# A change to a kernel

A Trainium2 kernel in raw Bass. Each change is traced through the code before it is run; then its result is given, and at the end why.

## The inputs

From the reference program:

~~~python
kernel_name = 'mk_adj_preln_d1_adj_r2_a1190a'
_drawn_inputs = setup_inputs
def setup_inputs(seed: int=0):
    np.random.seed(seed)
    _w = jnp.asarray
    def _rec_inputs():
        import jax
        import jax.numpy as jnp
        _gk = jax.random.key(seed)
        x = -0.0005207 + 1.001 * jax.random.normal(jax.random.fold_in(_gk, 1), (4096, 128), jnp.float32)
        _a = jax.random.bernoulli(jax.random.fold_in(_gk, 2), 0.00195312, (4096, 4096))
        _a = jnp.logical_or(_a, jnp.eye(4096, dtype=bool))
        _af = _a.astype(jnp.float32)
        _af = _af * jax.random.uniform(jax.random.fold_in(_gk, 3), (4096, 4096), jnp.float32, 0.05, 1)
        adj = _af
        return (x, adj)
    x, adj = _rec_inputs()
    def _L0_gnn_setup():
        import jax, jax.numpy as jnp
        import numpy as np
        D_IN = 128
        D_ATTN = 64
        STEPS = 2
        TOP_P = 0.9
        TAU = 1.0
        LN_EPS = 1e-05
        N_NODES = 4096
        def _top_p_attention(X, W1, W2, W3):
            q = X @ W1.T @ W2.T
            k = X @ W3.T
            logits = q @ k.T / TAU
            probs = jax.nn.softmax(logits, axis=-1)
            idx = jnp.argsort(-probs, axis=-1)
            sp = jnp.take_along_axis(probs, idx, axis=-1)
            cs = jnp.cumsum(sp, axis=-1)
            keep_sorted = cs - sp < TOP_P
            rows = jnp.arange(probs.shape[0])[:, None]
            mask = jnp.zeros(probs.shape, dtype=bool).at[rows, idx].set(keep_sorted)
            A = probs * mask
            return A / jnp.maximum(A.sum(-1, keepdims=True), 1e-12)
        key = jax.random.key(seed)
        ks = jax.random.split(key, 8)
        N, d, da, steps = (N_NODES, D_IN, D_ATTN, STEPS)
        X = jax.random.normal(ks[0], (N, d), dtype=jnp.float32)
        S = jax.random.uniform(ks[1], (N, N), dtype=jnp.float32)
        W1 = jax.random.normal(ks[2], (da, d), dtype=jnp.float32) / np.sqrt(d)
        W2 = jax.random.normal(ks[3], (da, da), dtype=jnp.float32) / np.sqrt(da)
        W3 = jax.random.normal(ks[4], (da, d), dtype=jnp.float32) / np.sqrt(d)
        U1 = jax.random.normal(ks[5], (steps, d, d), dtype=jnp.float32) / np.sqrt(d)
        U2 = jax.random.normal(ks[6], (steps, d, d), dtype=jnp.float32) / np.sqrt(d)
        ln_g = jnp.ones((d,), dtype=jnp.float32)
        ln_b = jnp.zeros((d,), dtype=jnp.float32)
        return {'X': X, 'S': S, 'W1': W1, 'W2': W2, 'W3': W3, 'U1': U1, 'U2': U2, 'ln_g': ln_g, 'ln_b': ln_b}
    _L0_gnn_all = _L0_gnn_setup()
    _L0_gnn_in = {k: v for k, v in _L0_gnn_all.items() if k in ('W1', 'W2', 'W3', 'U1', 'U2', 'ln_g', 'ln_b')}
    del _L0_gnn_all
    return {'x': x, 'adj': adj, 'L0_gnn_W1': _L0_gnn_in['W1'], 'L0_gnn_W2': _L0_gnn_in['W2'], 'L0_gnn_W3': _L0_gnn_in['W3'], 'L0_gnn_U1': _L0_gnn_in['U1'], 'L0_gnn_U2': _L0_gnn_in['U2'], 'L0_gnn_ln_g': _L0_gnn_in['ln_g'], 'L0_gnn_ln_b': _L0_gnn_in['ln_b']}
def setup_inputs(seed=0):
    import zlib
    import numpy as np
    out = dict(_drawn_inputs(seed))
    spreads = {'L0_gnn_ln_g': (1.0, 0.2), 'L0_gnn_ln_b': (0.0, 0.1)}
    factors = {}
    for name, (base, spread) in spreads.items():
        noise = np.random.default_rng([zlib.crc32(name.encode()), seed]).standard_normal(out[name].shape)
        drawn = base * np.exp(spread * noise) if base else spread * noise
        out[name] = jnp.asarray(drawn.astype(out[name].dtype))
    for name, factor in factors.items():
        out[name] = (out[name] * factor).astype(out[name].dtype)
    return out
~~~

## The kernel

This version passes the check below. Parts that the changes do not touch are left out, as marked.

~~~python
# ... lines 1 to 3 stand in the diff
F32 = mybir.dt.float32
BF16 = mybir.dt.bfloat16
I32 = mybir.dt.int32
ALU = mybir.AluOpType
ACT = mybir.ActivationFunctionType
AX = mybir.AxisListType
P = 128
STEPS = 2
TOP_P = 0.9
# ... lines 13 to 22 stand in the diff
    NB = N // BANK
    JC = 4
    AB = 4
    AC = NT // JC
    FILLS = NB + (PAIRS - 1) * (2 * NB + 2) + NB + 2
    xa_dram = nc.dram_tensor("xa_next", [N, D], F32, kind="Internal").ap()
    xf_dram = nc.dram_tensor("xf_next", [N, D], F32, kind="Internal").ap()
    z_dram = nc.dram_tensor("z_sum", [N, D], F32, kind="Internal").ap()
    def tiled(ap):
        return ap.rearrange("(t p) d -> p t d", p=P)
    with ExitStack() as ctx:
        def sb(name, shape, dt=F32):
            return ctx.enter_context(nc.sbuf_tensor(name, shape, dt))
        def sem(name):
            return ctx.enter_context(nc.semaphore(name))
        ps_logits = ctx.enter_context(nc.psum_tensor("ps_logits", [P, 2, CHUNK], F32))
        ps_turn = ctx.enter_context(nc.psum_tensor("ps_turn", [P, 2, BANK], F32))
        ps_att = ctx.enter_context(nc.psum_tensor("ps_att", [P, BANK], F32))
        ps_adj = ctx.enter_context(nc.psum_tensor("ps_adj", [P, BANK], F32))
        xa = sb("xa", [P, NT, D])
        xf = sb("xf", [P, NT, D])
        logits = sb("logits", [P, N])
        probs = sb("probs", [P, 2, N])
# ... lines 46 to 49 left out
        k_ba = sb("k_ba", [P, N], BF16)
        k_ca = sb("k_ca", [P, N], BF16)
        adj_buf = sb("adj_buf", [P, AB, JC, 2 * P])
        row_acc = sb("row_acc", [P, 4, 2 * P])
        x_pair = sb("x_pair", [P, 2, D])
# ... lines 55 to 80 stand in the diff
        loaded_x = sem("loaded_x")
        loaded_w = sem("loaded_w")
        normed = sem("normed")
        squared = sem("squared")
        consts = sem("consts")
# ... lines 86 to 93 left out
        logits_ready = sem("logits_ready")
        logits_taken = sem("logits_taken")
# ... lines 96 to 101 stand in the diff
        att_copied = sem("att_copied")
        adj_done = sem("adj_done")
        adj_copied = sem("adj_copied")
        adj_loaded = [sem(f"adj_loaded{c}") for c in range(AB)]
        adj_used = sem("adj_used")
        adj_summed = sem("adj_summed")
        rows_done = sem("rows_done")
        row_inv_ready = sem("row_inv_ready")
        x_pair_ready = sem("x_pair_ready")
        fin_ready = sem("fin_ready")
        z_ready = sem("z_ready")
        z_base_loaded = sem("z_base_loaded")
# ... lines 114 to 116 left out
        dve_seq = sem("dve_seq")
        pool_seq = sem("pool_seq")
# ... lines 119 to 125 left out
        def pairs(eng, body):
            body(0)
            with eng.Fori(1, PAIRS - 1) as p:
                body(p)
            body(PAIRS - 1)
        def is_first(p):
# ... lines 132 to 137 stand in the diff
        @block.sync
        def _(sp):
            sp.dma_start(xa[:], tiled(x)).then_inc(loaded_x, 16)
            sp.dma_start(eye_sb[:], eye).then_inc(loaded_w, 16)
            sp.dma_start(w1_sb[:], w1).then_inc(loaded_w, 16)
# ... lines 143 to 153 stand in the diff
                sp.to_reg(p * (2 * P) * 4)
                n = AC * (PAIRS * step + p)
                for c in chunks:
                    src = adj_t[c * JC * P:(c + 1) * JC * P, bass.ts(p, 2 * P)].rearrange("(j q) i -> q j i", q=P)
                    if not (step == 0 and is_first(p) and c < AB):
                        sp.wait_ge(adj_used, n - AB + c + 1)
# ... lines 160 to 164 left out
            def rows(ap, p):
                return tiled(ap)[:, bass.ts(p, 2), :]
            def store(step, p):
                sp.to_reg(p * 2 * P * D * 4)
                sp.wait_ge(z_ready, PAIRS * step + p + 1)
                sp.dma_start(rows(z_dram, p), z_pair[:]).then_inc(stored, 16)
                if step == 0:
                    sp.dma_start(rows(xa_dram, p), fin[:, 0, :, D:2 * D]).then_inc(stored, 16)
                    sp.dma_start(rows(xf_dram, p), fin[:, 1, :, D:2 * D]).then_inc(stored, 16)
            def load_base(p):
# ... lines 175 to 181 stand in the diff
                        load_base(p - 1)
                    if not is_last(p):
                        load_adj(step, p + 1)
                    if not is_first(p):
# ... lines 186 to 200 left out
            sp.wait_ge(step_done, 4)
            sp.dma_start(xa[:], tiled(z_dram)).then_inc(final_loaded, 16)
            sp.dma_start(xf[:], tiled(x)).then_inc(final_loaded, 16)
            sp.wait_ge(final_ready, 1)
            sp.dma_start(tiled(out), xf[:]).then_inc(out_stored, 16)
# ... lines 206 to 212 stand in the diff
            def build_qk(step):
                for g in range(NB):
# ... lines 215 to 223 left out
                    for j in range(BANK // P):
                        mm = pe.transpose(ps_turn[:, g % 2, j * P:(j + 1) * P], xa[:, 4 * g + j, :], eye_sb[:])
                    mm.then_inc(xt_ready, 1)
                    pe.wait_ge(xt_copied, n + 1)
                    if n >= 1:
                        pe.wait_ge(qk_split, n)
# ... lines 230 to 237 stand in the diff
                    for b in range(2):
                        dst = ps_logits[:, c % 2, b * BANK:(b + 1) * BANK]
                        cols = slice((2 * c + b) * BANK, (2 * c + b + 1) * BANK)
                        for m, (q, k) in enumerate(((q_ab, k_ab), (q_ab, k_ba), (q_ac, k_ca))):
                            mm = pe.matmul(dst, q[:, bass.ts(t, P)], k[:, cols], start=(m == 0), stop=(m == 2))
                    mm.then_inc(logits_ready, 1)
            def turn(step, t, par, base):
                pe.wait_ge(masked, NT * step + t + 1)
                for f in range(NB):
                    if not (isinstance(base, int) and base + f < 2):
                        pe.wait_ge(turn_free, base + f - 1)
                    for j in range(BANK // P):
                        blk = BANK // P * f + j
# ... lines 251 to 264 stand in the diff
            def adj_product(step, p, chunks):
                n = PAIRS * step + p
                for c in chunks:
                    if c == 0 and not (isinstance(n, int) and n == 0):
                        pe.wait_ge(adj_copied, n)
                    pe.wait_ge(adj_loaded[c % AB], (n * (AC // AB) + c // AB + 1) * 16)
                    for j in range(JC):
                        mm = pe.matmul(ps_adj[:, 0:2 * P], xf[:, JC * c + j, :], adj_buf[:, c % AB, j, :],
                                       start=(c == 0 and j == 0), stop=False, skip_group_check=True)
                    mm.then_inc(adj_used, 1)
                if chunks[-1] == AC - 1:
                    pe.wait_ge(x_pair_ready, n + 1)
                    for tile in range(2):
                        mm = pe.matmul(ps_adj[:, tile * P:(tile + 1) * P], x_pair[:, tile, :], eye_sb[:], start=False,
                                       stop=(tile == 1), skip_group_check=True)
                    mm.then_inc(adj_done, 1)
            def finish(step, p, base):
                n = PAIRS * step + p
                width = 2 * D if step == 0 else D
                for b, (src, ready) in enumerate(((att_t, att_copied), (adj_out_t, adj_copied))):
                    pe.wait_ge(ready, n + 1)
# ... lines 286 to 300 stand in the diff
                logits_of(step, 0)
                def body(p):
                    logits_of(step, 2 * p + 1)
# ... lines 304 to 320 stand in the diff
        @block.scalar
        def _(act):
            act.wait_ge(squared, 1)
            act.activation(logits[:], xa[:].rearrange("p t d -> p (t d)"), ACT.Square).then_inc(squared, 1)
# ... lines 325 to 328 left out
            def build_qk(step):
                for g in range(NB):
# ... lines 331 to 338 left out
                    for w in range(2):
                        act.activation(part[w][0], ps_logits[:, w, 0:BANK], ACT.Copy).then_inc(part1_ready, 1)
                    for w in range(2):
                        act.wait_ge(part1_sub, 2 * n + w + 1)
                        act.activation(part[w][1], rest[w], ACT.Copy).then_inc(part1_ready, 1)
# ... lines 344 to 351 stand in the diff
                    act.activation(probs_t[:, 4 * f:4 * f + 4, par * P:(par + 1) * P],
                                   ps_turn[:, f % 2, :].rearrange("p (j i) -> p j i", i=P),
                                   ACT.Copy).then_inc(turn_free, 1)
            def copy_adj(step, p):
                n = PAIRS * step + p
# ... lines 357 to 359 left out
                act.activation(adj_out_t[:], ps_adj[:, 0:2 * P], ACT.Copy).then_inc(adj_copied, 1)
            def fill_of_finish(step, p):
                if isinstance(p, int) and p < 0:
                    return FILLS * step
                return fill_base(step, p + 1) + NB + 2
            def copy_att(step, p):
                n = PAIRS * step + p
                act.wait_ge(att_done, n + 1)
                act.activation(att_t[:], ps_att[:, 0:2 * P], ACT.Copy).then_inc(att_copied, 1)
            def take_finished(step, p, base, b):
                width = 2 * D if step == 0 else D
                act.wait_ge(turn_full, base + b + 1)
                if b == 0:
                    act.wait_ge(masked, NT * step + 2 * p + 2)
                    if not (step == 0 and isinstance(p, int) and p == 0):
                        act.wait_ge(stored, stored_before(step, p))
                        act.wait_ge(z_ready, PAIRS * step + p)
# ... lines 377 to 379 left out
                for tile in range(2):
                    last = act.activation(fin[:, b, tile, 0:width], ps_turn[:, b, tile * 2 * D:tile * 2 * D + width],
                                          ACT.Copy, scale=inv[:, bass.ds(2 * p + tile, 1)])
                    last.then_inc(fin_ready, 1)
                act.drain().then_inc(turn_free, 1)
            for step in range(STEPS):
# ... lines 386 to 404 stand in the diff
                take_turned(base, 1)
                copy_att(step, PAIRS - 1)
                take_finished(step, PAIRS - 1, base + NB, 0)
                take_finished(step, PAIRS - 1, base + NB, 1)
            act.wait_ge(final_stat, 1)
            act.activation(logits[:], xa[:].rearrange("p t d -> p (t d)"), ACT.Square).then_inc(final_stat, 1)
            act.wait_ge(final_stat, 3)
            act.activation(stat[:, 3, :], stat[:, 2, :], ACT.Sqrt).then_inc(final_stat, 1)
        @block.gpsimd
# ... lines 414 to 426 stand in the diff
                    else:
                        pool.wait_ge(adj_summed, p * AC + c)
                        pool.tensor_tensor(row_acc[:], row_acc[:], adj_buf[:, c % AB], ALU.add)\
# ... lines 430 to 446 stand in the diff
                else:
                    pool.wait_ge(step_loaded, 32)
                def body(p):
                    n = PAIRS * step + p
                    if not (isinstance(n, int) and n == 0):
# ... lines 452 to 461 stand in the diff
                pool.sem_inc(step_done, 1)
        @block.vector
        def _(dve):
            chain = [0]
            def link(ins):
                chain[0] += 1
                ins.then_inc(dve_seq, 1)
                dve.wait_ge(dve_seq, chain[0])
            def restart():
                dve.sem_clear(dve_seq)
                chain[0] = 0
# ... lines 473 to 478 stand in the diff
            dve.wait_ge(squared, 2)
            link(dve.tensor_reduce(stat[:, 0, :], logits[:].rearrange("p (t d) -> p t d", d=D), AX.X, ALU.add))
            dve.tensor_scalar(stat[:, 2, :], stat[:, 0, :], 1.0 / D, LN_EPS, ALU.mult, ALU.add).then_inc(squared, 1)
            dve.wait_ge(squared, 4)
            link(dve.reciprocal(stat[:, 4, :], stat[:, 3, :]))
# ... lines 484 to 488 left out
            def build_qk(step):
                lo, hi = slice(0, DA), slice(DA, 2 * DA)
                for g in range(NB):
# ... lines 492 to 497 left out
                    for w, places in enumerate((((q_ab, 0, 1), (q_ac, 0, 2)),
# ... lines 499 to 501 left out
                        for dst, a, b in places:
                            dve.tensor_copy(dst[lo, cols], part[w][a][lo, :])
                            last = dve.tensor_copy(dst[hi, cols], part[w][b][hi, :])
                            if not (w == 1 and dst is k_ca):
                                link(last)
                            else:
                                last.then_inc(qk_split, 1)
            def take_logits(step, t, par):
                for c in range(NC):
# ... lines 511 to 550 stand in the diff
                def body(p):
                    take_logits(step, 2 * p + 1, 1)
                    search(step, 2 * p, 0)
                    if step == 0 and not is_first(p):
                        invert_rows(p - 1)
                    if not is_last(p):
                        take_logits(step, 2 * p + 2, 0)
                    search(step, 2 * p + 1, 1)
                pairs(dve, body)
                if step == 0:
                    invert_rows(PAIRS - 1)
            dve.wait_ge(final_loaded, 32)
            restart()
            link(dve.tensor_reduce(stat[:, 0, :], xa[:], AX.X, ALU.add))
            link(dve.tensor_scalar(stat[:, 1, :], stat[:, 0, :], 1.0 / D, None, ALU.mult))
            dve.tensor_tensor(xa[:], xa[:], spread(stat[:, 1, :]), ALU.subtract).then_inc(final_stat, 1)
# ... lines 567 to 597 left out
~~~

## The check

Each version is built for the chip and then run in the instruction-level simulator with its race detector on. The run must end, and the outputs must be finite and agree with the reference within bounds. A version can fail by a data race, a semaphore race, a deadlock, NaN or inf, wrong values, a read of memory that it has not written, or a refusal by the build. The simulator fills memory that was never written with NaN and refuses most reads of bytes that still belong to an earlier tile.

## Change 1, to the kernel above

~~~diff
--- before.py
+++ after.py
@@ -1,3 +1,4 @@
+import math
 from contextlib import ExitStack
 import concourse.bass as bass
 from concourse import mybir
@@ -13,10 +14,23 @@
 LN_EPS = 1e-5
 BANK = 512
 BISECTIONS = 42
+ROUND = 4e-6
+EVALS = (1, 2)
+GUESS = ((-14.8658, -0.6017, -0.04, -0.0704, 1.6025),
+         (-12.0063, -0.1983, 0.487, -0.7893, 1.3023))
+SAMPLE = 1024
+AHEAD = 20.0
+AHEAD_AGAIN = 14.0
+SHRINK = 20.0
+FEW = 30.0
+PIECES = 16
+ROUNDS = 7
 def program(nc, x, adj_t, w1, w2_t, w3_t, u1_t, u2_t, ln_g, ln_b, eye, out):
     N, D = x.shape
     DA = w1.shape[0]
     NT = N // P
+    LN2 = math.log(2.0)
+    LOG_NODES = math.log(N / math.sqrt(2 * math.pi))
     PAIRS = NT // 2
     CHUNK = 2 * BANK
     NC = N // CHUNK
@@ -55,26 +69,42 @@
         att_t = sb("att_t", [P, 2 * P])
         adj_out_t = sb("adj_out_t", [P, 2 * P])
         fin = sb("fin", [P, 2, 2, 2 * D])
-        z_base = sb("z_base", [P, 2, D])
+        z_base = fin[:, 0, :, D:2 * D]
         z_pair = sb("z_pair", [P, 2, D])
         eye_sb = sb("eye_sb", [P, P])
         ones = sb("ones", [P, 1])
-        zeros = sb("zeros", [P, 2 * P])
+        zeros = sb("zeros", [P, 1])
         w1_sb = sb("w1_sb", [DA, D])
         w2t_sb = sb("w2t_sb", [DA, DA])
         wq2 = sb("wq2", [D, 2, DA])
         wk2 = sb("wk2", [D, 2, DA])
-        u_eye = sb("u_eye", [D, STEPS, 2, 2 * D])
+        u_eye = sb("u_eye", [D, 2, 2 * D])
+        u_last = sb("u_last", [D, 2, D])
         gain = sb("gain", [P, D])
         shift = sb("shift", [P, D])
         row_inv = sb("row_inv", [P, NT])
         kept_inv = sb("kept_inv", [P, NT])
         chunk_max = sb("chunk_max", [P, NC])
         neg_max = sb("neg_max", [P, 2])
-        total = sb("total", [P, 2])
         stat = sb("stat", [P, 6, NT])
         s = sb("s", [P, 16])
-        sb_junk = sb("junk", [P, N], BF16)
+        below = sb("below", [P, N])
+        sample_out = sb("sample_out", [P, SAMPLE], BF16)
+        small = sb("small", [P, 8 * PIECES])
+        window = sb("window", [P, 8 * ROUNDS])
+        window_sum = sb("window_sum", [P, 8 * ROUNDS])
+        window_tmp = sb("window_tmp", [P, 8 * ROUNDS])
+        bad = sb("bad", [P, 32])
+        bad_t = sb("bad_t", [P, 32])
+        bad_any = sb("bad_any", [P, 8])
+        raw = sb("raw", [P, 2, 4])
+        mass_var = sb("mass_var", [P, 2, 2])
+        logs = sb("logs", [P, 2, 2])
+        expo = sb("expo", [P, 2, 4])
+        point = sb("point", [P, 2, 4])
+        g = sb("g", [P, 2, 16])
+        row_tmp = sb("row_tmp", [P, 2])
+        minus_one = sb("minus_one", [P, 1])
         x_t = probs_t[:, 0:2, :].rearrange("p a b -> p (a b)")
         part = [[probs_t[:, 4 + 4 * w + m, :].bitcast(BF16) for m in range(3)] for w in range(2)]
         rest = [probs_t[:, 12 + 2 * w:14 + 2 * w, :].rearrange("p a b -> p (a b)") for w in range(2)]
@@ -96,6 +126,10 @@
         max_ready = sem("max_ready")
         exp_ready = sem("exp_ready")
         masked = sem("masked")
+        stats_ready = sem("stats_ready")
+        guess_ready = sem("guess_ready")
+        point_ready = sem("point_ready")
+        eval_ready = sem("eval_ready")
         turn_full = sem("turn_full")
         turn_free = sem("turn_free")
         att_done = sem("att_done")
@@ -132,6 +166,10 @@
             return isinstance(p, int) and p == 0
         def is_last(p):
             return isinstance(p, int) and p == PAIRS - 1
+        def guesses(step, t):
+            return (EVALS[0] + 1) * t if step == 0 else (EVALS[0] + 1) * NT + (EVALS[1] + 1) * t
+        def evals(step, t):
+            return 2 * (EVALS[0] * t if step == 0 else EVALS[0] * NT + EVALS[1] * t)
         STORES = 3
         def stored_before(step, p):
             return 16 * (STORES * p if step == 0 else STORES * PAIRS + p)
@@ -143,11 +181,10 @@
             sp.dma_start(w2t_sb[:], w2_t).then_inc(loaded_w, 16)
             for half in range(2):
                 sp.dma_start(wk2[:, half, :], w3_t).then_inc(loaded_w, 16)
-            for step in range(STEPS):
-                sp.dma_start(u_eye[:, step, 0, 0:D], u2_t[step]).then_inc(loaded_w, 16)
-                sp.dma_start(u_eye[:, step, 1, 0:D], u1_t[step]).then_inc(loaded_w, 16)
-                for b in range(2):
-                    sp.dma_start(u_eye[:, step, b, D:2 * D], eye).then_inc(loaded_w, 16)
+            for b, u_t in enumerate((u2_t, u1_t)):
+                sp.dma_start(u_eye[:, b, 0:D], u_t[0]).then_inc(loaded_w, 16)
+                sp.dma_start(u_eye[:, b, D:2 * D], eye).then_inc(loaded_w, 16)
+                sp.dma_start(u_last[:, b, :], u_t[1]).then_inc(loaded_w, 16)
             sp.dma_start(gain[:], ln_g.unsqueeze(0).to_broadcast([P, D])).then_inc(loaded_w, 16)
             sp.dma_start(shift[:], ln_b.unsqueeze(0).to_broadcast([P, D])).then_inc(loaded_w, 16)
             def load_adj(step, p, chunks=range(AC)):
@@ -175,7 +212,7 @@
                 sp.to_reg(p * 2 * P * D * 4)
                 if not is_first(p):
                     sp.wait_ge(z_ready, PAIRS + p)
-                sp.dma_start(z_base[:], rows(z_dram, p)).then_inc(z_base_loaded, 16)
+                sp.dma_start(z_base, rows(z_dram, p)).then_inc(z_base_loaded, 16)
             for step in range(STEPS):
                 def body(p):
                     if step == 1 and not is_first(p):
@@ -206,7 +243,7 @@
             sp.wait_ge(out_stored, 16)
         @block.tensor
         def _(pe):
-            pe.wait_ge(loaded_w, 16 * (7 + 4 * STEPS - 0))
+            pe.wait_ge(loaded_w, 16 * 13)
             for half in range(2):
                 mm = pe.matmul(ps_att[:, half * DA:(half + 1) * DA], w1_sb[:], w2t_sb[:], start=True, stop=True)
             mm.then_inc(wq_ready, 1)
@@ -230,8 +267,8 @@
                     pe.matmul(ps_logits[:, 0, 0:BANK], wq2[:].rearrange("p a b -> p (a b)"), x_t, start=True, stop=True)
                     pe.matmul(ps_logits[:, 1, 0:BANK], wk2[:].rearrange("p a b -> p (a b)"), x_t, start=True,
                               stop=True).then_inc(qk_ready, 1)
-            def logits_of(step, t):
-                for c in range(NC):
+            def logits_of(step, t, chunks=range(NC)):
+                for c in chunks:
                     n = NC * NT * step + NC * t + c
                     if not (isinstance(n, int) and n < 2):
                         pe.wait_ge(logits_taken, n - 1)
@@ -251,14 +288,19 @@
                         mm = pe.transpose(ps_turn[:, f % 2, j * P:(j + 1) * P], probs[:, par, blk * P:(blk + 1) * P],
                                           eye_sb[:])
                     mm.then_inc(turn_full, 1)
+            def row_sums(p):
+                pe.wait_ge(adj_summed, (p + 1) * AC)
+                if not is_first(p):
+                    pe.wait_ge(row_inv_ready, p)
+                for tile in range(2):
+                    for m in range(4):
+                        mm = pe.matmul(ps_att[:, 2 * P + tile:2 * P + tile + 1], row_acc[:, m, tile * P:(tile + 1) * P],
+                                       ones[:], start=(m == 0), stop=(m == 3))
+                mm.then_inc(rows_done, 1)
             def att_product(step, p, turned):
                 pe.wait_ge(turn_free, turned)
                 if not (isinstance(p, int) and step == 0 and p == 0):
                     pe.wait_ge(att_copied, PAIRS * step + p)
-                    if step == 0:
-                        pe.wait_ge(row_inv_ready, p)
-                    elif is_first(p):
-                        pe.wait_ge(row_inv_ready, PAIRS)
                 for j in range(NT):
                     mm = pe.matmul(ps_att[:, 0:2 * P], xa[:, j, :], probs_t[:, j, :], start=(j == 0), stop=(j == NT - 1))
                 mm.then_inc(att_done, 1)
@@ -286,15 +328,8 @@
                     pe.wait_ge(turn_free, base + b - 1)
                     for tile in range(2):
                         mm = pe.matmul(ps_turn[:, b, tile * 2 * D:tile * 2 * D + width], src[:, tile * P:(tile + 1) * P],
-                                       u_eye[:, step, b, 0:width], start=True, stop=True)
+                                       (u_eye if step == 0 else u_last)[:, b, :], start=True, stop=True)
                     mm.then_inc(turn_full, 1)
-                if step == 0:
-                    pe.wait_ge(adj_summed, (p + 1) * AC)
-                    for tile in range(2):
-                        for m in range(4):
-                            mm = pe.matmul(ps_att[:, tile:tile + 1], row_acc[:, m, tile * P:(tile + 1) * P], ones[:],
-                                           start=(m == 0), stop=(m == 3))
-                    mm.then_inc(rows_done, 1)
             for step in range(STEPS):
                 build_qk(step)
                 pe.wait_ge(qk_split, NB * (step + 1))
@@ -304,17 +339,23 @@
                     if not is_first(p):
                         base = fill_base(step, p)
                         turn(step, 2 * p - 1, 1, base)
+                        if step == 0:
+                            row_sums(p - 1)
                         att_product(step, p - 1, base + NB)
                     adj_product(step, p, range(0, AC // 2))
+                    if not is_last(p):
+                        logits_of(step, 2 * p + 2, range(0, 2))
                     if not is_first(p):
                         finish(step, p - 1, base + NB)
                     if not is_last(p):
-                        logits_of(step, 2 * p + 2)
+                        logits_of(step, 2 * p + 2, range(2, NC))
                     turn(step, 2 * p, 0, FILLS * step if is_first(p) else base + NB + 2)
                     adj_product(step, p, range(AC // 2, AC))
                 pairs(pe, body)
                 base = fill_base(step, PAIRS)
                 turn(step, NT - 1, 1, base)
+                if step == 0:
+                    row_sums(PAIRS - 1)
                 att_product(step, PAIRS - 1, base + NB)
                 finish(step, PAIRS - 1, base + NB)
                 pe.drain().then_inc(step_done, 1)
@@ -344,8 +385,31 @@
             def exp_of(step, t, par):
                 n = NT * step + t
                 act.wait_ge(max_ready, n + 1)
+                if not (isinstance(n, int) and n == 0):
+                    act.wait_ge(stats_ready, 2 * n)
+                act.activation(sample_out[:], logits[:, 0:SAMPLE], ACT.Copy, accum_out=raw[:, par, 0:1])\
+                    .then_inc(stats_ready, 1)
+                act.wait_ge(stats_ready, 2 * n + 1)
+                act.activation(sample_out[:], logits[:, 0:SAMPLE], ACT.Square, bias=neg_max[:, par:par + 1],
+                               accum_out=raw[:, par, 1:2]).then_inc(stats_ready, 1)
                 act.activation(probs[:, par, :], logits[:], ACT.Exp, bias=neg_max[:, par:par + 1],
-                               accum_out=total[:, par:par + 1]).then_inc(exp_ready, 1)
+                               accum_out=mass_var[:, par, 0:1]).then_inc(exp_ready, 1)
+            def point_of(step, t, par, m):
+                act.wait_ge(guess_ready, guesses(step, t) + m + 1)
+                act.activation(point[:, par, :], expo[:, par, :], ACT.Exp).then_inc(point_ready, 1)
+            def measure(step, t, par):
+                unused = logits[:, 0:N // 2].bitcast(BF16)
+                for m in range(EVALS[step]):
+                    point_of(step, t, par, m)
+                    act.wait_ge(point_ready, guesses(step, t) + m + 1)
+                    if m == 0:
+                        act.wait_ge(exp_ready, NT * step + t + 1)
+                    for col, func in ((2, ACT.Relu), (3, ACT.Sign)):
+                        written = evals(step, t) + 2 * m + col - 2
+                        if not (isinstance(written, int) and written == 0):
+                            act.wait_ge(eval_ready, written)
+                        act.activation(unused, probs[:, par, :], func, scale=-1.0, bias=point[:, par, 0:1],
+                                       accum_out=raw[:, par, col:col + 1]).then_inc(eval_ready, 1)
             def take_turned(base, par):
                 for f in range(NB):
                     act.wait_ge(turn_full, base + f + 1)
@@ -386,19 +450,26 @@
                 build_qk(step)
                 act.wait_ge(qk_split, NB * (step + 1))
                 exp_of(step, 0, 0)
+                measure(step, 0, 0)
+                point_of(step, 0, 0, EVALS[step])
                 def body(p):
                     if not is_first(p):
                         base = fill_base(step, p)
                         copy_adj(step, p - 1)
                         take_turned(base, 1)
                     exp_of(step, 2 * p + 1, 1)
+                    measure(step, 2 * p + 1, 1)
                     if not is_first(p):
                         copy_att(step, p - 1)
+                    point_of(step, 2 * p + 1, 1, EVALS[step])
+                    if not is_first(p):
                         take_finished(step, p - 1, base + NB, 0)
                         take_finished(step, p - 1, base + NB, 1)
                     take_turned(FILLS * step if is_first(p) else base + NB + 2, 0)
                     if not is_last(p):
                         exp_of(step, 2 * p + 2, 0)
+                        measure(step, 2 * p + 2, 0)
+                        point_of(step, 2 * p + 2, 0, EVALS[step])
                 pairs(act, body)
                 base = fill_base(step, PAIRS)
                 copy_adj(step, PAIRS - 1)
@@ -414,13 +485,14 @@
         def _(pool):
             pool.memset(ones[:], 1.0).then_inc(consts, 1)
             pool.memset(zeros[:], 0.0).then_inc(consts, 1)
-            pool.wait_ge(consts, 2)
-            no_x = zeros[:, 0:D].unsqueeze(1).to_broadcast([P, 2, D])
-            no_row = zeros[:].unsqueeze(1).to_broadcast([P, JC, 2 * P])
-            def sum_rows(p):
-                if not is_first(p):
-                    pool.wait_ge(rows_done, p)
-                for c in range(AC):
+            pool.memset(minus_one[:], -1.0).then_inc(consts, 1)
+            pool.wait_ge(consts, 3)
+            no_x = zeros[:].unsqueeze(2).to_broadcast([P, 2, D])
+            no_row = zeros[:].unsqueeze(2).to_broadcast([P, JC, 2 * P])
+            def sum_rows(p, chunks):
+                for c in chunks:
+                    if c == 0 and not is_first(p):
+                        pool.wait_ge(rows_done, p)
                     pool.wait_ge(adj_loaded[c % AB], (p * (AC // AB) + c // AB + 1) * 16)
                     if c == 0:
                         pool.tensor_tensor(row_acc[:], adj_buf[:, c], no_row, ALU.add).then_inc(adj_summed, 1)
@@ -430,17 +502,114 @@
                             .then_inc(adj_summed, 1)
             def add_z(step, p):
                 n = PAIRS * step + p
+                restart()
                 pool.wait_ge(fin_ready, 4 * (n + 1))
                 if not (step == 0 and isinstance(p, int) and p == 0):
                     pool.wait_ge(stored, stored_before(step, p))
-                pool.tensor_tensor(z_pair[:], fin[:, 0, :, 0:D], fin[:, 1, :, 0:D], ALU.add).then_inc(pool_seq, 1)
-                pool.wait_ge(pool_seq, 1)
+                link(pool.tensor_tensor(z_pair[:], fin[:, 0, :, 0:D], fin[:, 1, :, 0:D], ALU.add))
                 if step == 0:
                     pool.tensor_tensor(z_pair[:], z_pair[:], xa[:, bass.ts(p, 2), :], ALU.add).then_inc(z_ready, 1)
                 else:
                     pool.wait_ge(z_base_loaded, (p + 1) * 16)
-                    pool.tensor_tensor(z_pair[:], z_pair[:], z_base[:], ALU.add).then_inc(z_ready, 1)
+                    pool.tensor_tensor(z_pair[:], z_pair[:], z_base, ALU.add).then_inc(z_ready, 1)
+            links = [0]
+            def link(ins):
+                links[0] += 1
+                ins.then_inc(pool_seq, 1)
+                pool.wait_ge(pool_seq, links[0])
+            def restart():
                 pool.sem_clear(pool_seq)
+                links[0] = 0
+            mul, add, sub, low, high = ALU.mult, ALU.add, ALU.subtract, ALU.min, ALU.max
+            def density(par, last):
+                mean, inv_var, base, tilt, qi, q = (g[:, par, i:i + 1] for i in range(6))
+                x, log_n = expo[:, par, 0:1], expo[:, par, 1:2]
+                link(pool.tensor_tensor(q, x, mean, sub))
+                link(pool.tensor_tensor(qi, q, inv_var, mul))
+                link(pool.tensor_scalar(tilt, qi, -0.5, 0.5, mul, add))
+                link(pool.tensor_tensor(q, q, qi, mul))
+                link(pool.tensor_scalar(log_n, q, -0.5, base, mul, add))
+                link(pool.tensor_scalar(log_n, log_n, 0.0, None, high))
+                link(pool.tensor_scalar(expo[:, par, 3:4], log_n, -1.0, None, mul))
+                link(pool.tensor_tensor(expo[:, par, 2:3], expo[:, par, 3:4], x, sub))
+                pool.sem_inc(guess_ready, 1)
+            def first_guess(step, t, par):
+                n = NT * step + t
+                mean, inv_var, base, tilt, _, var = (g[:, par, i:i + 1] for i in range(6))
+                x = expo[:, par, 0:1]
+                w = GUESS[step]
+                restart()
+                pool.wait_ge(stats_ready, 2 * (n + 1))
+                link(pool.tensor_tensor(var, raw[:, par, 1:2], zeros[:], add))
+                link(pool.tensor_scalar(mean, raw[:, par, 0:1], 1.0 / SAMPLE, neg_max[:, par:par + 1], mul, add))
+                link(pool.tensor_tensor(base, mean, mean, mul))
+                link(pool.tensor_scalar(var, var, 1.0 / SAMPLE, base, mul, sub))
+                link(pool.tensor_scalar(mass_var[:, par, 1:2], var, 1e-6, None, high))
+                pool.wait_ge(exp_ready, n + 1)
+                link(pool.tensor_tensor(inv_var, mass_var[:, par, 1:2], minus_one[:], ALU.pow))
+                link(pool.tensor_copy(logs[:, par, :], mass_var[:, par, :].bitcast(I32)))
+                link(pool.tensor_scalar(logs[:, par, :], logs[:, par, :], LN2 * 2.0 ** -23, (0.043 - 127) * LN2, mul, add))
+                link(pool.tensor_scalar(base, logs[:, par, 1:2], -0.5, LOG_NODES, mul, add))
+                link(pool.tensor_scalar(x, mean, w[1], w[0], mul, add))
+                link(pool.tensor_scalar(x, mass_var[:, par, 1:2], w[2], x, mul, add))
+                link(pool.tensor_scalar(x, logs[:, par, 1:2], w[3], x, mul, add))
+                link(pool.tensor_scalar(x, logs[:, par, 0:1], w[4], x, mul, add))
+                density(par, False)
+            def next_guess(step, t, par, m):
+                last = m == EVALS[step] - 1
+                col = [g[:, par, i:i + 1] for i in range(16)]
+                mean, inv_var, base, tilt, qi, q, count, count0, x0, n0, lack, move, scale, extra, inv_cut = col[:15]
+                cut, nodes, inv_mass, inv_n = (point[:, par, i:i + 1] for i in range(4))
+                x = expo[:, par, 0:1]
+                restart()
+                pool.wait_ge(point_ready, guesses(step, t) + m + 1)
+                pool.wait_ge(eval_ready, evals(step, t) + 2 * m + 2)
+                link(pool.tensor_tensor(inv_cut, inv_mass, nodes, mul))
+                link(pool.tensor_scalar(count, raw[:, par, 3:4], 0.5, N / 2.0, mul, add))
+                link(pool.tensor_scalar(lack, count, cut, raw[:, par, 2:3], mul, sub))
+                link(pool.tensor_scalar(extra, mass_var[:, par, 0:1], TOP_P - 1.0, None, mul))
+                link(pool.tensor_tensor(lack, lack, extra, add))
+                link(pool.tensor_tensor(move, lack, inv_mass, mul))
+                if last:
+                    link(pool.tensor_scalar(move, inv_n, -AHEAD, move, mul, add))
+                if m > 0:
+                    link(pool.tensor_tensor(x0, x0, x, sub))
+                    link(pool.tensor_tensor(n0, n0, nodes, add))
+                    link(pool.tensor_tensor(x0, x0, n0, mul))
+                    link(pool.tensor_scalar(x0, x0, 0.5, None, mul))
+                    link(pool.tensor_scalar(x0, x0, -1.0, x0, mul, high))
+                    link(pool.tensor_tensor(count0, count0, count, sub))
+                    link(pool.tensor_scalar(count0, count0, -1.0, count0, mul, high))
+                    link(pool.tensor_scalar(count0, count0, SHRINK, None, add))
+                    link(pool.tensor_tensor(count0, count0, minus_one[:], ALU.pow))
+                    link(pool.tensor_scalar(scale, x0, SHRINK, count0, add, mul))
+                    link(pool.tensor_tensor(move, move, scale, mul))
+                link(pool.tensor_scalar(move, move, 1.0, None, low))
+                link(pool.tensor_scalar(move, move, -1.0, None, high))
+                link(pool.tensor_scalar(tilt, tilt, move, 1.0, mul, add))
+                link(pool.tensor_tensor(move, move, tilt, mul))
+                link(pool.tensor_scalar(move, move, 0.9, None, low))
+                link(pool.tensor_scalar(move, move, -0.9, None, high))
+                if last:
+                    link(pool.tensor_tensor(lack, lack, inv_cut, mul))
+                    link(pool.tensor_tensor(lack, lack, count, sub))
+                    link(pool.tensor_scalar(lack, lack, FEW - N, 10.0, ALU.is_lt, mul))
+                    link(pool.tensor_tensor(x, x, lack, add))
+                else:
+                    link(pool.tensor_scalar(x0, x, 0.0, None, add))
+                    link(pool.tensor_scalar(n0, nodes, 0.0, None, add))
+                    link(pool.tensor_scalar(count0, count, 0.0, None, add))
+                link(pool.tensor_tensor(x, x, move, sub))
+                if last:
+                    pool.sem_inc(guess_ready, 1)
+                else:
+                    density(par, True)
+            def guess(step, t, par, between=None):
+                first_guess(step, t, par)
+                if between:
+                    between()
+                for m in range(EVALS[step]):
+                    next_guess(step, t, par, m)
             for step in range(STEPS):
                 if step == 0:
                     pool.wait_ge(normed, 2)
@@ -452,10 +621,18 @@
                         pool.wait_ge(adj_done, n)
                     rows_in = xf[:, bass.ts(p, 2), :]
                     pool.tensor_tensor(x_pair[:], rows_in, no_x, ALU.add).then_inc(x_pair_ready, 1)
+                    guess(step, 2 * p + 1, 1, (lambda: sum_rows(p, range(0, 2))) if step == 0 else None)
                     if step == 0:
-                        sum_rows(p)
+                        sum_rows(p, range(2, 4))
+                    if not is_last(p):
+                        guess(step, 2 * p + 2, 0, (lambda: sum_rows(p, range(4, 6))) if step == 0 else None)
+                    elif step == 0:
+                        sum_rows(p, range(4, 6))
+                    if step == 0:
+                        sum_rows(p, range(6, AC))
                     if not is_first(p):
                         add_z(step, p - 1)
+                guess(step, 0, 0)
                 pairs(pool, body)
                 add_z(step, PAIRS - 1)
                 pool.wait_ge(z_ready, PAIRS * (step + 1))
@@ -473,6 +650,7 @@
             def spread(v):
                 return v.unsqueeze(2).to_broadcast([P, NT, D])
             dve.wait_ge(loaded_x, 16)
+            link(dve.memset(bad[:], 0.0))
             link(dve.tensor_reduce(stat[:, 0, :], xa[:], AX.X, ALU.add))
             link(dve.tensor_scalar(stat[:, 1, :], stat[:, 0, :], 1.0 / D, None, ALU.mult))
             dve.tensor_tensor(xa[:], xa[:], spread(stat[:, 1, :]), ALU.subtract).then_inc(squared, 1)
@@ -511,40 +689,113 @@
                     n = NC * NT * step + NC * t + c
                     dve.wait_ge(logits_ready, n + 1)
                     if c == 0 and not (isinstance(n, int) and n == 0):
+                        dve.wait_ge(eval_ready, evals(step, t))
                         dve.wait_ge(exp_ready, NT * step + t)
                     dve.tensor_scalar(logits[:, c * CHUNK:(c + 1) * CHUNK], ps_logits[:, c % 2, :], 1.0, None,
                                       ALU.mult, ALU.max, accum_out=chunk_max[:, c:c + 1]).then_inc(logits_taken, 1)
                 dve.wait_ge(logits_taken, NC * NT * step + NC * t + NC)
                 dve.tensor_reduce(neg_max[:, par:par + 1], chunk_max[:], AX.X, ALU.max, negate=True)\
                     .then_inc(max_ready, 1)
-            goal, low, high, mid, mass, up, gate = (s[:, i:i + 1] for i in range(7))
-            def search(step, t, par):
-                e = probs[:, par, :]
-                restart()
-                dve.wait_ge(exp_ready, NT * step + t + 1)
-                link(dve.tensor_scalar(goal, total[:, par:par + 1], TOP_P, None, ALU.mult))
+            mul, add, sub, is_lt, is_le, is_ge, is_gt = (ALU.mult, ALU.add, ALU.subtract, ALU.is_lt, ALU.is_le,
+                                                         ALU.is_ge, ALU.is_gt)
+            goal, low, high, mid, mass, up, gate, cut, tail, lack, eighth, over, slack, b1, b2, top = (
+                s[:, i:i + 1] for i in range(16))
+            def all_bad():
+                link(dve.transpose(bad_t[:], bad[:]))
+                link(dve.tensor_reduce(bad_any[:, 0:1], bad_t[:], AX.X, ALU.max))
+                for quad in range(4):
+                    ins = dve.tensor_copy(bad_any[0:1, 1 + quad:2 + quad], bad_any[32 * quad:32 * quad + 1, 0:1])
+                    chain[0] += 1
+                    ins.then_inc(dve_seq, 1)
+                dve.wait_ge(dve_seq, chain[0])
+                link(dve.tensor_reduce(bad_any[0:1, 5:6], bad_any[0:1, 1:5], AX.X, ALU.max))
+                return dve.value_load(bad_any[0:1, 5:6].bitcast(I32))
+            def window_cut(e, par):
+                total = mass_var[:, par, 0:1]
+                link(dve.scalar_tensor_tensor(out=below[:], in0=e, scalar=top, in1=e, op0=is_le, op1=mul, accum_out=tail))
+                link(dve.tensor_scalar(lack, total, TOP_P - 1.0, tail, mul, add))
+                width = N // PIECES
+                for i in range(PIECES):
+                    chain[0] += 1
+                    dve.max(small[:, 8 * i:8 * i + 8], below[:, i * width:(i + 1) * width]).then_inc(dve_seq, 1)
+                dve.wait_ge(dve_seq, chain[0])
+                link(dve.tensor_reduce(eighth, small[:].rearrange("p (i k) -> p i k", k=8)[:, :, 7], AX.X, ALU.max))
+                for r in range(ROUNDS):
+                    best = window[:, 8 * r:8 * r + 8]
+                    link(dve.max(best, small[:]))
+                    if r < ROUNDS - 1:
+                        link(dve.match_replace(small[:], best, small[:], -1.0))
+                link(dve.tensor_tensor_scan(window_sum[:], window[:], window[:], 0.0, add, ALU.max))
+                link(dve.tensor_tensor(window_tmp[:], window_sum[:], window[:], sub))
+                link(dve.tensor_scalar(window_tmp[:], window_tmp[:], lack, 4.0, is_ge, mul))
+                link(dve.tensor_tensor(window_tmp[:], window_tmp[:], window[:], add))
+                link(dve.tensor_reduce(cut, window_tmp[:], AX.X, ALU.min))
+                link(dve.scalar_tensor_tensor(out=window_tmp[:], in0=window[:], scalar=cut, in1=window[:], op0=is_ge,
+                                              op1=mul, accum_out=mass))
+                link(dve.tensor_scalar(slack, total, ROUND, None, mul))
+                link(dve.tensor_scalar(over, mass, lack, None, sub))
+                link(dve.tensor_scalar(b1, over, slack, 0.0, add, is_lt))
+                link(dve.tensor_scalar(b2, over, cut, slack, sub, is_ge))
+                link(dve.tensor_scalar(b1, eighth, cut, b1, is_ge, add))
+                link(dve.tensor_tensor(bad[:, 0:1], b1, b2, add))
+            def move_top(par):
+                inv_n = point[:, par, 3:4]
+                link(dve.reciprocal(up, top))
+                link(dve.tensor_scalar(up, lack, up, AHEAD_AGAIN, mul, sub))
+                link(dve.tensor_scalar(up, up, inv_n, 0.8, mul, ALU.min))
+                link(dve.tensor_scalar(up, up, -0.8, None, ALU.max))
+                link(dve.tensor_scalar(gate, up, 0.5, -1.0, mul, add))
+                link(dve.tensor_scalar(gate, gate, up, 1.0, mul, add))
+                link(dve.tensor_tensor(top, top, gate, mul))
+            def general_cut(e, par):
+                link(dve.tensor_scalar(goal, mass_var[:, par, 0:1], TOP_P, None, mul))
                 link(dve.memset(low, 0.0))
                 link(dve.memset(high, 2.0))
                 with dve.Fori(0, BISECTIONS) as _i:
                     restart()
-                    link(dve.tensor_scalar(mid, low, high, 0.5, ALU.add, ALU.mult))
-                    link(dve.scalar_tensor_tensor(out=junk, in0=e, scalar=mid, in1=e, op0=ALU.is_gt, op1=ALU.mult,
+                    link(dve.tensor_scalar(mid, low, high, 0.5, add, mul))
+                    link(dve.scalar_tensor_tensor(out=below[:], in0=e, scalar=mid, in1=e, op0=is_gt, op1=mul,
                                                   accum_out=mass))
-                    link(dve.tensor_scalar(up, mass, goal, mid, ALU.is_ge, ALU.mult))
-                    link(dve.tensor_scalar(gate, mass, goal, 4.0, ALU.is_ge, ALU.mult))
+                    link(dve.tensor_scalar(up, mass, goal, mid, is_ge, mul))
+                    link(dve.tensor_scalar(gate, mass, goal, 4.0, is_ge, mul))
                     link(dve.tensor_scalar(low, low, up, None, ALU.max))
-                    link(dve.tensor_scalar(high, gate, mid, high, ALU.add, ALU.min))
+                    link(dve.tensor_scalar(high, gate, mid, high, add, ALU.min))
                 restart()
-                link(dve.scalar_tensor_tensor(out=e, in0=e, scalar=low, in1=e, op0=ALU.is_gt, op1=ALU.mult,
-                                              accum_out=mass))
+                link(dve.scalar_tensor_tensor(out=below[:], in0=e, scalar=high, in1=e, op0=is_gt, op1=mul, accum_out=mass))
+                link(dve.reciprocal(up, high))
+                link(dve.tensor_scalar(gate, goal, mass, up, sub, mul))
+                link(dve.tensor_scalar(gate, gate, 1.0, None, add))
+                link(dve.tensor_scalar(below[:], e, high, None, ALU.is_equal))
+                link(dve.tensor_tensor_scan(below[:], below[:], below[:], 0.0, add, ALU.max))
+                link(dve.scalar_tensor_tensor(out=below[:], in0=below[:], scalar=gate, in1=e, op0=is_lt, op1=mul))
+                link(dve.scalar_tensor_tensor(out=below[:], in0=e, scalar=high, in1=below[:], op0=is_ge, op1=mul))
+                link(dve.scalar_tensor_tensor(out=e, in0=e, scalar=high, in1=e, op0=is_gt, op1=mul))
+                link(dve.tensor_tensor(e, e, below[:], ALU.max))
+                link(dve.memset(cut, 1e-30))
+            def search(step, t, par):
+                e = probs[:, par, :]
+                restart()
+                dve.wait_ge(point_ready, guesses(step, t + 1))
+                link(dve.tensor_scalar(top, point[:, par, 0:1], 1.0, None, mul))
+                window_cut(e, par)
+                failed = all_bad()
+                with dve.If(failed > 0):
+                    move_top(par)
+                    window_cut(e, par)
+                    failed_again = all_bad()
+                    with dve.If(failed_again > 0):
+                        general_cut(e, par)
+                    dve.end_ifs()
+                dve.end_ifs()
+                restart()
+                link(dve.scalar_tensor_tensor(out=e, in0=e, scalar=cut, in1=e, op0=is_ge, op1=mul, accum_out=mass))
                 link(dve.tensor_scalar(up, mass, 1e-12, None, ALU.max))
                 dve.reciprocal(kept_inv[:, bass.ds(t, 1)], up).then_inc(masked, 1)
             def invert_rows(p):
                 restart()
                 dve.wait_ge(rows_done, p + 1)
-                link(dve.tensor_scalar(s[:, 8:10], ps_att[:, 0:2], 1.0, None, ALU.add))
-                dve.reciprocal(row_inv[:, bass.ts(p, 2)], s[:, 8:10]).then_inc(row_inv_ready, 1)
-            junk = sb_junk[:]
+                link(dve.tensor_scalar(row_tmp[:], ps_att[:, 2 * P:2 * P + 2], 1.0, None, ALU.add))
+                dve.reciprocal(row_inv[:, bass.ts(p, 2)], row_tmp[:]).then_inc(row_inv_ready, 1)
             for step in range(STEPS):
                 build_qk(step)
                 take_logits(step, 0, 0)
~~~

### Trace

1. Hunks in order.
- Constants; `EVALS = (1, 2)`.
- Buffers: `z_base` aliases `fin[:, 0, :, D:2*D]`; `u_eye` split into `u_eye`/`u_last`; `junk` and `total` gone; `below` (16 KiB), `sample_out`, `g` and small tiles added.
- Semaphores `stats_ready`, `guess_ready`, `point_ready`, `eval_ready`; counters `guesses`, `evals`.
- SP: six weight loads; `load_base` into the alias.
- PE: wait `16 * 13`; `logits_of` by chunks; `row_sums` writes `ps_att[:, 256:258]`; `finish` reads `u_last`; body reordered.
- ACT: two sample activations into `sample_out`; `point_of`; `measure` writes into `logits`.
- Pool: `guess` chains, `sum_rows` in pieces, `restart` in `add_z`.
- DVE: `bad` memset, `eval_ready` wait, new `search`, `invert_rows` at columns 256:258.

2. Load count. eye, w1, w2t, two wk2, six U/eye loads, gain, shift make 13. The old wait was 7 + 8 = 15 with eight U/eye loads, so 13 fits.

3. Space per partition. Removed: junk 8192, zeros 1020, z_base 1024, u_eye 4096 to 2048. Added: below 16384, sample_out 2048, u_last 1024, small tiles about 1.9 KiB. Net about +9 KiB. Printed: xa, xf, logits 48 KiB, probs 32, k_ba and k_ca 16, adj_buf 16, row_acc 4, below 16, which is 132. `probs_t` is 32 KiB, judged from its use as `[:, j, :]` with 256 columns, and q_ab, q_ac, k_ab add about 24, giving 188. Small tiles add about 15, near 203 KiB of about 208. The declarations in lines 46 to 49 are left out, so the byte total cannot be formed.

4. Name `g`. The loops `for g in range(NB)` sit inside `build_qk`, so `g` is local there. Pool's `g[:, par, ...]` sees the tile.

5. Counters, step 0. Each tile gives two `guess_ready` increments (density, then the last `next_guess`), two `point_ready`, two `eval_ready`. For t=3, `point_of` waits 7 and 8; `search` waits `guesses(0, 4)` = 8. In step 1 each tile gives three; `guesses(1, 0)` = 64, matching 32 x 2, and `evals(1, 0)` = 64. Counts agree.

6. `sample_out`. Copy of tile n waits `stats_ready >= 2n`, the previous Square's completion. Square waits `2n + 1`. Both writes are chained by those waits.

7. `measure` writes `logits[:, 0:2048]` as bf16. It waits `exp_ready >= n + 1` for Exp's read. Square's read of `logits[:, 0:1024]` is covered by `point_of`'s `guess_ready` wait, because Pool increments only after `stats_ready >= 2(n+1)`. DVE's next `take_logits` waits `eval_ready >= evals(step, t)` before overwriting. Closed on both sides.

8. `point` reuse. `point_of(t, m=0)` writes `point[:, par]`, last read by `search(t-2)`. ACT's `take_turned` for tile t-2 precedes it, and PE's `turn` waited `masked`. For `point_of(m=1)`, Pool reads of `point` are linked before `sem_inc(guess_ready)`. `neg_max[par]` is rewritten two tiles later, behind `eval_ready`. Ordered.

9. PSUM bank `ps_att`, one bank of 512 fp32. Accesses in step 0:
- PE `row_sums(p-1)` writes columns 256:258, then increments `rows_done`.
- PE `att_product(p-1)` writes columns 0:256 straight after.
- DVE `invert_rows(p-1)` reads 256:258 after `rows_done >= p`.
- ACT `copy_att(p-1)` reads 0:256 after `att_done >= p`.

The diff removes `pe.wait_ge(row_inv_ready, p)` from `att_product`. Is the DVE read still kept apart from PE's 32 matmuls in that bank? With p=1, `att_product(0)` waits only `turn_free >= base + NB`; the `att_copied` wait is skipped for step 0, p 0. `invert_rows(0)` waits `rows_done >= 1` and comes after `search(0, 2, 0)` in DVE's body 1, as the printed body shows.

10. A chain through DVE's earlier waits might order it. `search(0, 2, 0)` waits `point_ready >= guesses(0, 3)` = 6, raised by ACT's `point_of(0, 2, 0, 1)` at the end of ACT body 0, before any attention work. `take_logits(0, 3, 1)` waits `logits_ready` for tile 3, which PE issues at the start of body 1, before `turn`, `row_sums(0)` and `att_product(0)`. It also waits `eval_ready` and `exp_ready` for tile 2, from ACT body 0. None of these implies `att_done >= 1`. `rows_done >= 1` is attached to the last `row_sums` matmul, which precedes `att_product`. So DVE's read and PE's writes to the same bank and quadrants have no order in either direction. The Trainium skill, PSUM — Partial Sum Buffer, states that two engines on one bank × quadrant collide even at disjoint columns, and that guards go by bank, not address.

11. The same read against ACT's `copy_att(0)`. ACT waits `att_done`, DVE waits `rows_done`. Before `copy_att(0)` ACT runs `exp_of(0, 3)` and `measure(0, 3)`; `max_ready >= 4` comes from `take_logits(3)`, which precedes `invert_rows(0)`. No order results. That page counts a ScalarE read with a VectorE read as a collision too. In the old code the row sums came in `finish`, after `att_copied`, and the next `att_product` waited `row_inv_ready`; both guards are gone.

12. `row_sums(p)` against `copy_att(p-1)`. It waits `row_inv_ready >= p` but not `att_copied`. PE's `finish(p-1)` waited `att_copied` earlier, which closes it. Written-bits: each `start=True` clears the bank's bits, but groups run one after another, and the sums' data stays readable.

13. `z_base` alias. In step 1 `take_finished` writes only `0:D`. The step-0 store of `fin[:, 0, :, D:2D]` for the last pair must complete before `load_base(0)`; the step boundary in lines 186 to 200 is left out. Later loads wait `z_ready >= PAIRS + p`.

14. Deadlock. Pool's `sum_rows(p, 0..1)` waits `rows_done >= p` between `first_guess(2p+1)` and `next_guess`. PE's `row_sums(p-1)` needs `turn(2p-1)` and `adj_summed >= 8p`, both from earlier work, so it is met. Chunks 4 to 5 need SP to reload buffers after `adj_used` and, in hidden lines 160 to 164, probably `adj_summed`. PE's second `adj_product` half follows `turn(2p)`, which needs only `search(2p)`. No cycle shows in the printed lines.

15. Semaphore clears. Each `restart` follows a wait that reached the last link count. In `search`, `chain[0]` keeps counting inside the `If`, and a `restart` follows, so a skipped branch leaves no unmet wait.

16. Operands. `ALU.pow` on Pool, `is_lt` on Pool, the 128×32 DVE transpose, and single-partition copies from 32, 64, 96 to 0: the Trainium skill does not say whether the first two build. `bad` columns 1 to 31 are set by the memset; `count0`, `x0`, `n0` are written at m=0 before m=1 reads them.

17. Weighing. The unordered accesses to bank `ps_att` in steps 10 and 11 are structural and first arise in body 1 of step 0, at `invert_rows(0)` against `att_product(0)` and `copy_att(0)`. A build refusal over space or an operand would come earlier but is not shown by the printed lines. The forecast is a PSUM bank conflict reported as a data race.

Verdict before the run: it fails with a data race (chance of passing: 20 in 100).

### Result

The version failed with a data race.

~~~text
PsumBankConflict: PSUM bank conflict (core 0): DVE READ(ps_att) and the earlier Activation READ(ps_att) both use PSUM bank 6, partitions 0-31, and nothing orders them: the earlier instruction is Activation instruction #88 and engine DVE is only synchronized with Activation instructions through #79.
Prior Instruction I-2342 : ACT Activation wait:S[att_done]>=R[Activation_Activation_pairs_fori_2267_i_snap_2270] out=[dt.float32@att_t_set:[[256, 128], [1, 256]]] in=[dt.float32@ps_att_set:[[512, 128], [1, 256]], 0, 1, 0] func=ActivationFunctionType.Copy  update:S[att_copied]++1
Current Instruction I-5852 : DVE TensorScalarPtr wait:S[rows_done]>=R[DVE_DVE_pairs_fori_5560_i_snap_5563] out=[dt.float32@row_tmp_set:[[2, 128], [1, 2]]] in=[dt.float32@ps_att_set+256:[[512, 128], [1, 2]], 1] op0=AluOpType.add reverse0=False op1=AluOpType.bypass reverse1=False apply_transpose=False is_tensor_scalar_addr=False is_scalar_tensor_tensor=False is_tensor_tensor_scan=False negate_second_output=False  update:S[dve_seq]++1
~~~

## Trying a fix

Steps 9 to 11 found it: bank 6 is `ps_att`; Activation #88 is `copy_att`, and the DVE instruction waiting `rows_done` is `invert_rows`. In step 0 `att_product(p)` must wait `row_inv_ready >= p + 1`, which orders both `att_product` and `copy_att` behind that read.

~~~diff
--- before.py
+++ after.py
@@ -300,4 +300,6 @@
             def att_product(step, p, turned):
                 pe.wait_ge(turn_free, turned)
+                if step == 0:
+                    pe.wait_ge(row_inv_ready, p + 1)
                 if not (isinstance(p, int) and step == 0 and p == 0):
                     pe.wait_ge(att_copied, PAIRS * step + p)
~~~

The bank now passes from `row_sums` to `invert_rows`, `att_product` and `copy_att`; `finish` waits `att_copied` before the next `row_sums`. The new wait needs `search(2p)`, whose guess and point belong to body p-1, and `rows_done`, raised just before it, so no cycle appears. What remains is a fault in later pairs or step 1, such as the `z_base` alias or wrong values, that the early stop hid. Passing is likelier than not. Chance of passing: 74 in 100.

The patched version passed the check.

The run confirms that the wait orders the bank, in the simulator; the patched version was not run on a chip. The patch cures the fault; inside the loop it also keeps `att_product(p)` from running beside `search(2p + 2)`, which stands before `invert_rows(p)` on DVE. `row_sums`' own `row_inv_ready` wait is now already met. "The new wait needs `search(2p)`" holds when p is the body that calls `att_product(p - 1)`; for the patch's `att_product(p)` it is `search(2p + 2)`, whose guess and point belong to body p. In the tail, `att_product(step, PAIRS - 1, ...)` waits behind `search` of tile NT - 1, for which `turn` has waited already.

## Why change 1 failed

The rule comes from the message and from the Trainium skill, PSUM — Partial Sum Buffer, which agree: two engines on one bank × quadrant must be ordered, even for two reads of disjoint columns. In the earlier kernel `finish` wrote the sums after waiting on `att_copied`, and the next `att_product` waited on `row_inv_ready`.

A chip would be harmed whenever the accesses overlap in time: that page reports error 1004 and mostly wrong read data (not run).

The trace in hindsight. Step 11 decided it, naming the reported pair; step 10's pair goes unreported, and the patched version orders it too. False steps:
- Step 3, "small tiles about 1.9 KiB": the declarations sum to 1740 bytes, 1.7 KiB. "Small tiles add about 15, near 203 KiB" is also low: the printed declarations outside the 188 KiB sum to 19500 bytes before any padding, about 19 KiB, so the total is near 207.
- Step 5, "In step 1 each tile gives three": that holds for `guess_ready` and `point_ready`; `eval_ready` gets four, two for each of the two evaluations, as `evals` counts.
- Step 9, "the `att_copied` wait is skipped": p=1 runs inside `Fori`, so `p - 1` is not an int and the wait is issued for 0, met at once.
- Step 11, "both guards are gone": the `row_inv_ready` wait moved into `row_sums`, which still puts the next pair's `att_product` behind the read. What was lost is the order between the read and the same pair's `att_product` and `copy_att`, because the sums now come before them.
- Step 14, "needs only `search(2p)`": `turn` also waits on `turn_free`.

Steps 3, 13 and 14 rested on left-out lines or a guess. The build accepted the space and step 16's operands. The patched version keeps the `z_base` alias and the restarts in `search`, settling those only for the simulated run and the branches that it took.

To carry over. When a change puts a second result into spare columns of a PSUM bank or moves the matmul that fills it, list every engine touching that bank and find a semaphore chain for each pair of accesses by different engines to one 32-partition quadrant of it, reads against reads included. Check which removed waits used to supply those chains.
